# A change to a kernel

A Trainium2 kernel in raw Bass. Each change is traced through the code before it is run; then its result is given, and at the end why.

## The inputs

From the reference program:

~~~python
kernel_name = 'mk_vit_tower_d1_tok_img768_r4_4915f4'
~~~

The reference program's inputs, by name, type and shape:

~~~text
x: float32 [4, 3, 64, 64]
L0_tok_W0: float32 [64, 48]
L0_tok_b0: float32 [64]
L0_tok_W1: float32 [64, 192]
L0_tok_b1: float32 [64]
L0_tok_W2: float32 [64, 768]
L0_tok_b2: float32 [64]
L0_tok_Wf: float32 [192, 192]
L0_tok_bf: float32 [192]
L0_tok_idx0: int32 [4096]
L0_tok_idx1: int32 [1024]
L0_tok_idx2: int32 [256]
L0_attn_W_qkv: float32 [2304, 192]
L0_attn_W_out: float32 [192, 768]
L0_ffn_Wr: float32 [192, 8]
L0_ffn_w1: float32 [8, 192, 768]
L0_ffn_w3: float32 [8, 192, 768]
L0_ffn_w2: float32 [8, 768, 192]
L0_ffn_s1: float32 [192, 768]
L0_ffn_s3: float32 [192, 768]
L0_ffn_s2: float32 [768, 192]
~~~

## The kernel

This version passes the check below. Parts that the changes do not touch are left out, as marked.

~~~python
from contextlib import ExitStack
import numpy as np
import concourse.bass as bass
from concourse import mybir
ALU = mybir.AluOpType
ACT = mybir.ActivationFunctionType
AX = mybir.AxisListType
F32 = mybir.dt.float32
F32R = mybir.dt.float32r
I32 = mybir.dt.int32
P = 128
B = 4
CH = 3
GP = 16
EMB = 64
TOK = 256
N = B * TOK
# ... lines 18 to 24 stand in the diff
PAIRS = HEADS // 2
LOGIT_GAIN = 8.0
EXPERTS = 8
FF = 768
FM = FF // P
CAP = 320
CT = (P, P, CAP - 2 * P)
SLOTS = EXPERTS * CAP
# ... lines 33 to 43 stand in the diff
            return ctx.enter_context(nc.semaphore(name))
        def sb(name, shape, dt=F32, where=ctx):
            return where.enter_context(nc.sbuf_tensor(name, shape, dt))
        slots_in = nc.dram_tensor("slots_in", [SLOTS, RW], F32, kind="Internal").ap()
        bank = ctx.enter_context(nc.psum_tensor("bank", [P, 8, 512], F32))
        ident = sb("ident", [P, P])
# ... lines 50 to 68 stand in the diff
        hv = sb("hv", [P, NT])
        rstd = sb("rstd", [P, NT])
        nt1 = sb("nt1", [P, NT])
# ... lines 72 to 79 stand in the diff
        rowsum = sb("rowsum", [P, 2, 2], F32, early)
        rinv = sb("rinv", [P, 2, 2], F32, early)
        tok = ExitStack()
        idx0 = sb("idx0_s", [P, 2 * GP], I32, tok)
        idx1 = sb("idx1_s", [P, 8], I32, tok)
        idx2 = sb("idx2_s", [P, 2], I32, tok)
# ... lines 86 to 97 left out
        wft = sb("wft", [P, 2, D], F32, tok)
        x0t = sb("x0t", [GP * CH, 2, B, P], F32, tok)
        x1t = sb("x1t", [96, 2, B, 64], F32, tok)
        x2t = sb("x2t", [96, 8, B, 16], F32, tok)
        o1s = sb("o1s", [P, 2, EMB], F32, tok)
        o2s = sb("o2s", [EMB, EMB], F32, tok)
# ... lines 104 to 112 stand in the diff
        prob_t = sb("prob_t", [P, 2, 2, TOK], F32, early)
        ot = sb("ot", [P, PAIRS, TOK], F32, early)
# ... lines 115 to 122 stand in the diff
        slot = sb("slot", [P, 2, NT], I32, late)
        base = sb("base", [P, 2, NT], F32, late)
        oh = sb("oh", [P, 2, NT, EXPERTS], F32, late)
        big = [sb(f"rt{i}", [P, NT, EXPERTS], F32, late) for i in range(6)]
        sml = [sb(f"rs{i}", [P, NT], F32, late) for i in range(8)]
        ranking = ExitStack()
        oh_t = sb("oh_t", [P, 2, N], F32R, ranking)
        sc_hi = sb("sc_hi", [P, N], F32R, ranking)
        sc_lo = sb("sc_lo", [P, N], F32R, ranking)
        cmp = sb("cmp", [P, N], F32, ranking)
# ... lines 133 to 140 stand in the diff
        wqkv_in = sem("wqkv_in")
        wo_in = sem("wo_in")
        wr_in = sem("wr_in")
        w2s_in = sem("w2s_in")
        g2_in, g1_in = sem("g2_in"), sem("g1_in")
        g0_in = [sem("g0_in_half0"), sem("g0_in_half1")]
        raw_in = [sem("raw_in_0"), sem("raw_in_1")]
        w2e_in = [sem("w2e_in_0"), sem("w2e_in_1")]
        xd_in = [sem("xd_in_0"), sem("xd_in_1")]
        empty_ready = sem("empty_ready")
# ... lines 151 to 153 left out
        added = [sem("added_0"), sem("added_1")]
# ... lines 155 to 160 left out
        wq_split = sem("wq_split")
# ... lines 162 to 164 left out
        xt_hi_ready = sem("xt_hi_ready")
        xt_lo_ready = sem("xt_lo_ready")
        proj_done = sem("proj_done")
        q_ready = sem("q_ready")
        k_ready = sem("k_ready")
        vproj_done = sem("vproj_done")
# ... lines 171 to 177 left out
        pv_done = sem("pv_done")
        o_ready = sem("o_ready")
# ... lines 180 to 185 stand in the diff
        xs1_ready = sem("xs1_ready")
        x2t_done = sem("x2t_done")
        x2_hi_ready = sem("x2_hi_ready")
        x2_lo_ready = sem("x2_lo_ready")
        wr_split = sem("wr_split")
# ... lines 191 to 205 left out
        xd_hi_ready = sem("xd_hi_ready")
        xd_lo_ready = sem("xd_lo_ready")
        ye_done = sem("ye_done")
        ye_copied = sem("ye_copied")
# ... lines 210 to 214 left out
        X2_BANK = (6, 7, 6, 1)
        MSTEPS = [(c, m) for c in range(N // SHARED_CHUNK) for m in range(FM)]
        GROUPS = [(k, g) for k in range(2) for g in range(NT // 4)]
        block = ctx.enter_context(nc.Block())
        @block.sync
# ... lines 220 to 226 stand in the diff
                sp.dma_start(dst[:], ins[src]).then_inc(consts_in, 16)
            sp.dma_start(wr_raw[:], ins["wr"]).then_inc(wr_in, 16)
            sp.dma_start(raw_qkv, ins["wqkv"]).then_inc(wqkv_in, 16)
            sp.dma_start(wo[:], ins["wo"]).then_inc(wo_in, 16)
            sp.dma_start(w2s[:], ins["w2"][EXPERTS]).then_inc(w2s_in, 16)
            for e in range(2):
                sp.dma_start(w2e[:, e], ins["w2"][e]).then_inc(w2e_in[e], 16)
            sp.wait_ge(empty_ready, 2)
            rows = slots_in.rearrange("(q p r) d -> q p (r d)", p=P, r=INIT_ROWS)
            for q in range(SLOTS // (P * INIT_ROWS)):
                sp.dma_start(rows[q], empty[:].rearrange("p r d -> p (r d)")).then_inc(slots_empty, 16)
# ... lines 238 to 247 stand in the diff
            sp.wait_ge(scattered, 16 * 2 * NT)
            def load_slots(e, par):
# ... lines 250 to 266 stand in the diff
            pool.wait_ge(idx_in, 16 * 3)
            for j in range(2):
                nc.gpsimd.indirect_dma_start(out=g2[:, j, :], out_offset=None, in_=ins["x2"],
                                             in_offset=bass.IndirectOffsetOnAxis(ap=idx2[:, j:j + 1], axis=0)).then_inc(g2_in, 16)
            for j in range(8):
                nc.gpsimd.indirect_dma_start(out=g1[:, j, :], out_offset=None, in_=ins["x1"],
                                             in_offset=bass.IndirectOffsetOnAxis(ap=idx1[:, j:j + 1], axis=0)).then_inc(g1_in, 16)
            for half in range(2):
                for g in range(GP):
# ... lines 276 to 289 stand in the diff
            nc.gpsimd.memset(oh_t[:].bitcast(F32), 0.0).then_inc(late_zeroed, 1)
            pool.wait_ge(slots_empty, 16 * SLOTS // (P * INIT_ROWS))
            for i, (k, g) in enumerate(GROUPS):
                pool.wait_ge(slot_ready, i + 1)
                if k == 1 and g == 0:
                    pool.wait_ge(xs1_ready, 1)
                for t in range(4 * g, 4 * g + 4):
                    nc.gpsimd.indirect_dma_start(out=slots_in, out_offset=bass.IndirectOffsetOnAxis(ap=slot[:, k, t:t + 1], axis=0),
                                                 in_=xs[:, k, t, :], in_offset=None, bounds_check=SLOTS - 1,
                                                 oob_is_err=False).then_inc(scattered, 16)
            def add_rows(e, par, before=None):
                if before is not None:
                    pool.wait_ge(added[1 - par], before)
# ... lines 303 to 327 stand in the diff
            pool.wait_ge(added[1], 48 * EXPERTS // 2)
# ... lines 329 to 338 stand in the diff
                t = nc.tensor.transpose(bank[0:96, 0, b * P:(b + 1) * P], s2g[:, b], ident[:])
            t.then_inc(pe_tok, 1)
            pe.wait_ge(grouped, 2)
            for b in range(B):
                t = nc.tensor.transpose(bank[0:96, 1, b * P:(b + 1) * P], s1g[:, b], ident[:])
# ... lines 344 to 355 left out
            for half in range(2):
                mm(bank[0:EMB, 6 + half, :], o2s[:], i2m[:, half], start=True, stop=True).then_inc(pe_tok, 1)
# ... lines 358 to 361 left out
            for half in range(2):
# ... lines 363 to 370 left out
                for b in range(B):
                    dst = bank[:, (2, 6)[half] + b // 2, b % 2 * D:(b % 2 + 1) * D]
                    mm(dst, cat_a[:, half, b], wft[:, 0], start=True, stop=False)
                    t = mm(dst, cat_b[:, half, b], wft[0:EMB + 1, 1], start=False, stop=True)
                    if b == 1:
                        t.then_inc(fused, 1)
                t.then_inc(fused, 1)
            def turn_x(b):
# ... lines 379 to 392 stand in the diff
                if p == 0:
                    pe.wait_ge(xt_lo_ready, b + 1)
                project(p * P)
            def project_k(b, p):
                pe.wait_ge(q_ready, PAIRS * b + p + 1)
# ... lines 398 to 407 stand in the diff
                    pe.wait_ge(q_ready, PAIRS * b + hd // 2 + 1)
                    pe.wait_ge(k_ready, PAIRS * b + hd // 2 + 1)
# ... lines 410 to 425 left out
            def values(b, hd):
# ... lines 427 to 434 left out
                rows = slice(hd % 2 * DH, (hd % 2 + 1) * DH)
# ... lines 436 to 445 left out
            pe.wait_ge(wq_split, 2)
# ... lines 447 to 490 left out
            def turn_x2(q):
                pe.wait_ge(xn2_ready, 2 * q + 2)
                if q == 0:
                    pe.wait_ge(v_ready, 4 * B)
                if q == 2:
# ... lines 496 to 526 stand in the diff
            logits(range(NT - 2))
            shared_hidden(0)
# ... lines 529 to 547 left out
            for i in range(2 * NT):
# ... lines 549 to 554 left out
                for half in range(2):
                    dst = bank[:, b0 + half, :]
                    cols = slice(half * 512, (half + 1) * 512)
# ... lines 558 to 567 left out
            pe.wait_ge(hid_ready, len(MSTEPS))
# ... lines 569 to 575 left out
            def turn_slots(e, par, first=False):
                if first:
                    pe.wait_ge(ys_read, NT)
                else:
                    pe.wait_ge(xd_lo_ready, e)
# ... lines 581 to 587 stand in the diff
            def expert(e, par, last):
# ... lines 589 to 595 stand in the diff
                    turn_slots(e + 1, 1 - par)
                pe.wait_ge(w2e_in[par], 16 * (e_pair_now[0] + 1))
                pe.wait_ge(hid_ready, len(MSTEPS) + FM * e + FM)
                for s, rows in enumerate(CT):
                    if not (isinstance(e, int) and 3 * e + s < 2):
                        pe.wait_ge(ye_copied, 3 * e + s - 1)
                    for m in range(FM):
                        t = mm(bank[0:rows, 2 + (3 * par + s) % 2, 0:D], he[:, m, s * P:s * P + rows], w2e[:, par, m],
                               start=(m == 0), stop=(m == FM - 1))
                    t.then_inc(ye_done, 1)
# ... lines 606 to 618 left out
        def _(sc):
            fn = nc.scalar.activation
            def copied(step, *ops):
                sc.wait_ge(pe_tok, STEP[step])
                for x in ops:
                    last = x()
                last.then_inc(tok_copied, 1)
# ... lines 626 to 633 left out
            for half in range(2):
                copied(f"t0_{half}", lambda: fn(x0t[:, half].rearrange("p b t -> p (b t)"), bank[0:GP * CH, half, :], ACT.Copy))
                copied(f"a_{half}", lambda: fn(cat_a[:, half].rearrange("p b t -> p (b t)"), bank[:, 4 + half, :],
                                               ACT.Identity, bias=bcat[:, 0:1]))
                for q in range(2):
                    sc.wait_ge(fused, 2 * half + q + 1)
                    fn(h[:].rearrange("p (b i) d -> p i b d", i=2)[:, half, 2 * q:2 * q + 2],
# ... lines 641 to 647 stand in the diff
            def copy_v(n, side, sh, bk):
                sc.wait_ge(vproj_done, n)
                fn(v[:, sh, side * (INNER // 2):(side + 1) * (INNER // 2)], bank[:, bk, 0:INNER // 2], ACT.Copy).then_inc(v_ready, 1)
            def exps(b, hd):
                sc.wait_ge(max_ready, HEADS * b + hd + 1)
                for half in range(2):
                    last = fn(prob[:, hd % 2, half], bank[:, hd % 2, half * TOK:(half + 1) * TOK], ACT.Exp,
                              bias=negmax[:, hd % 2, half:half + 1], accum_out=rowsum[:, hd % 2, half:half + 1])
                last.then_inc(exp_done, 1)
            def copy_probs(b, hd):
# ... lines 658 to 661 left out
                fn(prob_t[:, hd % 2].rearrange("p s t -> p (s t)"), bank[:, 2 + hd % 2, :], ACT.Copy).then_inc(pt_ready, 1)
            def copy_o(b, p):
                sc.wait_ge(pv_done, HEADS * b + 2 * p + 2)
                fn(ot[:, p], bank[:, 5, 0:TOK], ACT.Copy).then_inc(o_ready, 1)
# ... lines 666 to 671 left out
            def image(b, last):
                for hd in range(HEADS):
# ... lines 674 to 685 left out
                    if hd == 7 and not last:
                        sc.wait_ge(proj_done, HEADS * (b + 1))
# ... lines 688 to 693 left out
                    if hd == 9 and not last:
                        sc.wait_ge(pv_done, HEADS * b + HEADS // 2)
                        copy_v(4 * b + 5, 0, 0, 7)
                    if hd == 10 and not last:
                        copy_v(4 * b + 6, 0, 1, 6)
# ... lines 699 to 705 stand in the diff
            def silu(n, m, w):
                sc.wait_ge(gu_done, n + 1)
                if not (isinstance(n, int) and n < 2):
                    sc.wait_ge(hid_ready, n - 1)
                fn(gate[:, m % 2, 0:w], bank[:, 4 + 2 * (m % 2), 0:w], ACT.Silu).then_inc(gate_ready, 1)
            for n in range(NPRE):
                silu(n, MSTEPS[n][1], SHARED_CHUNK)
# ... lines 713 to 719 stand in the diff
            sc.wait_ge(late_zeroed, 3)
            sc.wait_ge(sct_done, 1)
            fn(sc_hi[0:EXPERTS], bank[0:EXPERTS, 0:2, :].rearrange("p a c -> p (a c)"), ACT.Copy).then_inc(sct_copied, 1)
            sc.wait_ge(sct_done, 2)
            fn(oh_t[0:EXPERTS, 0], bank[0:EXPERTS, 2:4, :].rearrange("p a c -> p (a c)"), ACT.Copy).then_inc(sct_copied, 1)
            sc.wait_ge(sct_done, 3)
            fn(oh_t[0:EXPERTS, 1], bank[0:EXPERTS, 0:2, :].rearrange("p a c -> p (a c)"), ACT.Copy).then_inc(sct_copied, 1)
            for n in range(NPRE, len(MSTEPS)):
# ... lines 728 to 741 stand in the diff
                if not last:
                    split_slots(e + 1)
                copy_out(e, par, stored)
            split_slots(0)
            expert(0, 0, False)
# ... lines 747 to 753 left out
        def _(vec):
            ts, tt, stt = nc.vector.tensor_scalar, nc.vector.tensor_tensor, nc.vector.scalar_tensor_tensor
            steps = [0]
            offset = [0]
            def step(x):
                x.then_inc(dve, 1)
                steps[0] += 1
# ... lines 761 to 779 stand in the diff
                vec.wait_ge(landed, 16 * g)
                nc.vector.tensor_copy(dst.rearrange("p b (g c) -> p b g c", g=g),
                                      src.rearrange("p g (b c) -> p b g c", b=B)).then_inc(grouped, 1)
            regroup(1)
            regroup(2)
            def inv_std(m, a, n):
                cols = slice(a, a + n)
# ... lines 787 to 801 left out
            for q in range(2):
                vec.wait_ge(h_in, q + 1)
# ... lines 804 to 806 left out
            vec.wait_ge(h_in, 3)
            half_moments(1, (0,))
            inv_std(mv, B, 1)
            def normalize(b):
                for half in range(2):
# ... lines 812 to 822 stand in the diff
                nc.vector.tensor_copy(kz[0:DH, p % 2, 0], bank[0:DH, 4, 0:TOK])
                nc.vector.tensor_copy(kz[DH:P, p % 2, 1], bank[DH:P, 4, 0:TOK]).then_inc(k_ready, 1)
            def head_max(b, hd):
                vec.wait_ge(scores_done, HEADS * b + hd + 1)
                nc.vector.tensor_reduce(negmax[:, hd % 2], bank[:, hd % 2, :].rearrange("p (h s) -> p h s", h=2), AX.X, ALU.max,
                                        negate=True).then_inc(max_ready, 1)
            def head_norm(b, hd):
                vec.wait_ge(exp_done, HEADS * b + hd + 1)
# ... lines 831 to 838 left out
            vec.wait_ge(h_in, 4)
# ... lines 840 to 844 left out
            def image(b, last):
                for hd in range(HEADS):
# ... lines 847 to 859 left out
                    if hd == 5 and not last:
                        vec.wait_ge(xt_done, b + 1)
# ... lines 862 to 868 left out
                    if hd == 8 and last:
                        vec.wait_ge(proj_done, HEADS * B)
# ... lines 871 to 874 left out
                for half in range(2):
                    vec.wait_ge(oproj_done, 2 * b + half + 1)
                    ht = h[:, bass.ds(2 * b + half, 1)].rearrange("p o d -> p (o d)")
                    st = stats2[:, bass.ds(2 * b + half, 1)].rearrange("p o d -> p (o d)")
                    tt(ht, bank[:, 7 - half, 0:D], ht, ALU.add).then_inc(resid_done, 1)
# ... lines 880 to 890 stand in the diff
                per_image = HEADS + 2
# ... lines 892 to 901 left out
            def wide(x):
                return x.unsqueeze(2).to_broadcast([P, NT, EXPERTS])
            def mul_hidden(n, m, dst, w):
                vec.wait_ge(gate_ready, n + 1)
                tt(dst, gate[:, m % 2, 0:w], bank[:, 5 + 2 * (m % 2), 0:w], ALU.mult).then_inc(hid_ready, 1)
            done = [0]
            def shared_mul():
                n = done[0]
                if n < len(MSTEPS):
                    c, m = MSTEPS[n]
                    mul_hidden(n, m, hs[:, m, c * SHARED_CHUNK:(c + 1) * SHARED_CHUNK], SHARED_CHUNK)
                    done[0] += 1
# ... lines 914 to 921 stand in the diff
            ls, pr, key, tmp8, score = big[0][:], big[2][:], big[3][:], big[5][:], big[4][:]
            vec.wait_ge(logits_done, 1)
            lg = bank[:, 0, 0:NT * EXPERTS].rearrange("p (t e) -> p t e", t=NT)
            step(nc.vector.tensor_reduce(m1, lg, AX.X, ALU.max))
            tt(ls, lg, wide(m1), ALU.subtract).then_inc(lsh_ready, 1)
            vec.wait_ge(ex_ready, 1)
# ... lines 928 to 937 left out
            choose(0, pr, p1, i1)
            shared_mul()
            step(stt(pr, oh[:, 0], -2.0, pr, ALU.mult, ALU.add))
            choose(1, pr, p2, i2)
            shared_mul()
# ... lines 943 to 952 stand in the diff
            vec.wait_ge(topk_ready, 1)
            step(ts(base[:, 0], i1, float(CAP), None, ALU.mult))
            step(ts(base[:, 1], i2, float(CAP), None, ALU.mult))
            shared_mul()
            vec.wait_ge(late_zeroed, 3)
            vec.wait_ge(sct_copied, 1)
            tt(sc_lo[0:EXPERTS], bank[0:EXPERTS, 0:2, :].rearrange("p a c -> p (a c)"), sc_hi[0:EXPERTS].bitcast(F32),
               ALU.subtract).then_inc(sc_lo_ready, 1)
            n_group = 0
            for i in range(2 * NT):
# ... lines 963 to 969 stand in the diff
                if t:
                    step(ts(cmp[:, 0:t * P], rows[:, 0:t * P], own, None, ALU.is_ge, ALU.add, rk[:, k, t, 0:1]))
                step(ts(cmp[:, t * P:N], rows[:, t * P:N], own, None, ALU.is_gt, ALU.add, rk[:, k, t, 1:2]))
                stt(cmp[:, t * P:(t + 1) * P], rows[:, t * P:(t + 1) * P], own, tri[:], ALU.is_equal, ALU.mult,
# ... lines 974 to 976 left out
                if t % 4 == 3:
                    g = slice(t - 3, t + 1)
                    r, s = s1[:, g], m1[:, g]
                    vec.wait_ge(rank_read, i + 1)
# ... lines 981 to 983 left out
                    tt(slot[:, k, g], s, base[:, k, g], ALU.add).then_inc(slot_ready, 1)
                    n_group += 1
                    vec.wait_ge(slot_ready, n_group)
            while done[0] < len(MSTEPS):
                shared_mul()
# ... lines 989 to 1012 stand in the diff
    i0 = np.floor(pos).astype(np.int64)
    i1 = np.minimum(i0 + 1, n_in - 1)
    w = (pos - i0).astype(np.float32)
    m = np.zeros((n_in, n_out), np.float32)
    m[i0, np.arange(n_out)] += np.float32(1.0) - w
    m[i1, np.arange(n_out)] += w
    return m
def _layout(x, W0, b0, W1, b1, W2, b2, Wf, bf, idx0, idx1, idx2, Wqkv, Wout, Wr, w1, w3, w2, s1, s3, s2):
# ... lines 1021 to 1047 left out
    rows = np.arange(P * INIT_ROWS).reshape(P, INIT_ROWS)
    a["trash_no"] = (TRASH + rows % CAP).astype(np.int32)
    a["token_no"] = np.arange(N, dtype=np.int32).reshape(NT, P).T
# ... lines 1051 to 1061 stand in the diff
def kernel(x, L0_tok_W0, L0_tok_b0, L0_tok_W1, L0_tok_b1, L0_tok_W2, L0_tok_b2, L0_tok_Wf, L0_tok_bf,
           L0_tok_idx0, L0_tok_idx1, L0_tok_idx2, L0_attn_W_qkv, L0_attn_W_out, L0_ffn_Wr, L0_ffn_w1, L0_ffn_w3,
# ... lines 1064 to 1071 left out
    ins = {k: nc.dram_tensor(f"in_{k}", a.shape, mybir.dt.from_np(a.dtype), kind="ExternalInput").ap() for k, a in arrays.items()}
# ... lines 1073 to 1076 left out
~~~

## The check

Each version is built for the chip and then run in the instruction-level simulator with its race detector on. The run must end, and the outputs must be finite and agree with the reference within bounds. A version can fail by a data race, a semaphore race, a deadlock, NaN or inf, wrong values, a read of memory that it has not written, or a refusal by the build. The simulator fills memory that was never written with NaN and refuses most reads of bytes that still belong to an earlier tile.

## Change 1, to the kernel above

~~~diff
--- before.py
+++ after.py
@@ -18,7 +18,9 @@
 NT = N // P
 D = 192
 KC = 2
-KD = D // KC
+TAIL = D - P
+DW = P + 2 * TAIL
+PLANES = 3
 HEADS = 12
 DH = 64
 INNER = HEADS * DH
@@ -33,11 +35,11 @@
 DROPPED = 8192.0
 SHARED_CHUNK = 512
 RSQRT_START = float(0x5F3759DF)
-RW = D + 2
+RW = DW + 2
 INIT_ROWS = 5
 TRASH = N
 LN_EPS = 1e-5
-W13 = 2 * KC * FF
+W13 = 2 * FF
 def vit_tower(nc, ins, out):
     with ExitStack() as ctx:
         def sem(name):
@@ -50,19 +52,17 @@
         tri = sb("tri", [P, P])
         iota8 = sb("iota8", [P, NT, EXPERTS])
         h = sb("h", [P, NT, D])
-        raw = sb("raw", [P, 2, W13])
-        ws_hi = sb("ws_hi", [KD, W13], F32R)
-        ws_lo = sb("ws_lo", [KD, W13], F32R)
-        we_hi = sb("we_hi", [KD, 2, W13], F32R)
-        we_lo = sb("we_lo", [KD, 2, W13], F32R)
+        x2_lo = sb("x2_lo", [P, KC, N], F32R)
+        raw = sb("raw", [P, 2, KC * W13])
+        ws = sb("ws", [P, PLANES, W13], F32R)
+        we = sb("we", [P, 2, PLANES, W13], F32R)
         w2s = sb("w2s", [P, FM, D])
         w2e = sb("w2e", [P, 2, FM, D])
         empty = sb("empty", [P, INIT_ROWS, RW])
         token_no = sb("token_no", [P, NT], I32)
         trash_no = sb("trash_no", [P, INIT_ROWS], I32)
-        wr_raw = sb("wr_raw", [KD, KC, EXPERTS])
-        wr_hi = sb("wr_hi", [KD, KC, EXPERTS], F32R)
-        wr_lo = sb("wr_lo", [KD, KC, EXPERTS], F32R)
+        wr_raw = sb("wr_raw", [P, KC, EXPERTS])
+        wr = sb("wr", [P, PLANES, EXPERTS], F32R)
         stats = sb("stats", [P, NT, 6])
         mv = sb("mv", [P, NT, 2])
         ve = sb("ve", [P, NT])
@@ -72,8 +72,7 @@
         stats2 = sb("stats2", [P, NT, 6])
         mv2 = sb("mv2", [P, NT, 2])
         early = ExitStack()
-        wq_hi = sb("wq_hi", [KD, KC, 3 * INNER], F32R, early)
-        wq_lo = sb("wq_lo", [KD, KC, 3 * INNER], F32R, early)
+        wq = sb("wq", [P, PLANES, 3 * INNER], F32R, early)
         wo = sb("wo", [P, PAIRS, D], F32, early)
         kz = sb("kz", [P, 2, 2, TOK], F32, early)
         negmax = sb("negmax", [P, 2, 2], F32, early)
@@ -104,9 +103,9 @@
         cat_a = sb("cat_a", [P, 2, B, P], F32, tok)
         cat_b = sb("cat_b", [EMB + 1, 2, B, P], F32, tok)
         tok.close()
-        xn = sb("xn", [P, 2, D], F32, early)
-        xt_hi = sb("xt_hi", [KD, KC, TOK], F32R, early)
-        xt_lo = sb("xt_lo", [KD, KC, TOK], F32R, early)
+        xn = sb("xn", [P, 2, DW], F32, early)
+        xt_hi = sb("xt_hi", [P, KC, TOK], F32R, early)
+        xt_lo = sb("xt_lo", [P, KC, TOK], F32R, early)
         qt = sb("qt", [P, 2, TOK], F32, early)
         v = sb("v", [P, 2, INNER], F32, early)
         prob = sb("prob", [P, 2, 2, TOK], F32, early)
@@ -115,8 +114,7 @@
         early.close()
         late = ctx.enter_context(ExitStack())
         xs = sb("xs", [P, 2, NT, RW], F32, late)
-        x2_hi = sb("x2_hi", [KD, KC, N], F32R, late)
-        x2_lo = sb("x2_lo", [KD, KC, N], F32R, late)
+        x2_hi = sb("x2_hi", [P, KC, N], F32R, late)
         hs = sb("hs", [P, FM, N], F32, late)
         gate = sb("gate", [P, 2, 512], F32, late)
         rk = sb("rk", [P, 2, NT, 4], F32, late)
@@ -133,8 +131,9 @@
         ranking.close()
         he = sb("he", [P, FM, CAP], F32, late)
         xd = sb("xd", [P, 2, 3, RW], F32, late)
-        xd_hi = sb("xd_hi", [KD, KC, CAP], F32R, late)
-        xd_lo = sb("xd_lo", [KD, KC, CAP], F32R, late)
+        wn = sb("wn", [P, 2, 3, 2], F32, late)
+        xd_hi = sb("xd_hi", [P, KC, CAP], F32R, late)
+        xd_lo = sb("xd_lo", [P, KC, CAP], F32R, late)
         ye = sb("ye", [P, 2, 3, D], F32, late)
         consts_in = sem("consts_in")
         idx_in = sem("idx_in")
@@ -180,6 +179,7 @@
         oproj_done = sem("oproj_done")
         resid_done = sem("resid_done")
         pool_hi = sem("pool_hi")
+        pool_lo = sem("pool_lo")
         reg_waited = sem("reg_waited")
         raw_split = sem("raw_split")
         xn2_ready = sem("xn2_ready")
@@ -220,7 +220,7 @@
         def _(sp):
             for dst, src in ((idx2, "idx2"), (idx1, "idx1"), (idx0, "idx0")):
                 sp.dma_start(dst[:], ins[src]).then_inc(idx_in, 16)
-            raw_qkv = raw[0:KD].rearrange("p a c -> p (a c)")[:, 0:KC * 3 * INNER]
+            raw_qkv = raw[:].rearrange("p a c -> p (a c)")[:, 0:KC * 3 * INNER]
             for dst, src in ((ident, "ident"), (w2t, "w2t"), (w1t, "w1t"), (w0t, "w0t"), (i1m, "i1m"), (i2m, "i2m"),
                              (bcat, "bcat"), (wft, "wft"), (tri, "tri"), (iota8, "iota8"), (token_no, "token_no"),
                              (trash_no, "trash_no")):
@@ -238,10 +238,10 @@
             sp.dma_start(out[TRASH:TRASH + CAP].rearrange("(p r) d -> p r d", r=INIT_ROWS),
                          empty[0:CAP // INIT_ROWS, :, 0:D]).then_inc(out_base, 16)
             sp.wait_ge(wq_split, 2)
-            sp.dma_start(raw[0:KD, 0], ins["w13"][EXPERTS]).then_inc(raw_in[0], 16)
-            sp.dma_start(raw[0:KD, 1], ins["w13"][0]).then_inc(raw_in[1], 16)
+            sp.dma_start(raw[:, 0], ins["w13"][EXPERTS]).then_inc(raw_in[0], 16)
+            sp.dma_start(raw[:, 1], ins["w13"][0]).then_inc(raw_in[1], 16)
             sp.wait_ge(raw_split, 1)
-            sp.dma_start(raw[0:KD, 0], ins["w13"][1]).then_inc(raw_in[0], 16)
+            sp.dma_start(raw[:, 0], ins["w13"][1]).then_inc(raw_in[0], 16)
             for t in range(NT):
                 sp.wait_ge(ys_read, t + 1)
                 sp.dma_start(out[t * P:(t + 1) * P], h[:, t]).then_inc(out_base, 16)
@@ -250,17 +250,29 @@
                 full = slots_in[bass.ds(e * CAP, 2 * P), :].rearrange("(t p) d -> p t d", p=P)
                 sp.dma_start(xd[:, par, 0:2, :], full).then_inc(xd_in[par], 16)
                 sp.dma_start(xd[0:CT[2], par, 2, :], slots_in[bass.ds(e * CAP + 2 * P, CT[2]), :]).then_inc(xd_in[par], 16)
+            def load_up(e, par):
+                sp.wait_ge(raw_split, e + 2)
+                sp.dma_start(raw[:, 1 - par], ins["w13"][bass.ds(e + 2, 1)].rearrange("o p c -> (o p) c")).then_inc(raw_in[1 - par], 16)
+            def load_down(e, par):
+                sp.wait_ge(ye_done, 3 * e + 3)
+                sp.dma_start(w2e[:, par], ins["w2"][bass.ds(e + 2, 1)].rearrange("o p m d -> (o p) m d")).then_inc(w2e_in[par], 16)
             load_slots(0, 0)
             load_slots(1, 1)
-            with sp.Fori(0, EXPERTS // 2 - 1) as ee:
+            load_up(0, 0)
+            sp.wait_ge(xd_lo_ready, 1)
+            load_slots(2, 0)
+            load_up(1, 1)
+            load_down(0, 0)
+            sp.wait_ge(xd_lo_ready, 2)
+            load_slots(3, 1)
+            with sp.Fori(1, EXPERTS // 2 - 1) as ee:
                 for par in range(2):
                     e = 2 * ee + par
-                    sp.wait_ge(raw_split, e + 2)
-                    sp.dma_start(raw[0:KD, 1 - par], ins["w13"][bass.ds(e + 2, 1)].rearrange("o k c -> (o k) c")).then_inc(raw_in[1 - par], 16)
-                    sp.wait_ge(ye_done, 3 * e + 3)
-                    sp.dma_start(w2e[:, par], ins["w2"][bass.ds(e + 2, 1)].rearrange("o p m d -> (o p) m d")).then_inc(w2e_in[par], 16)
-                    sp.wait_ge(added[par], 48 * (ee + 1))
+                    load_up(e, par)
+                    load_down(e - 1, 1 - par)
+                    sp.wait_ge(xd_lo_ready, e + 1)
                     load_slots(e + 2, par)
+            load_down(EXPERTS - 3, 1)
         @block.gpsimd
         def _(pool):
             nc.gpsimd.memset(empty[:], 0.0).then_inc(empty_ready, 1)
@@ -276,14 +288,20 @@
                     c = half * GP + g
                     nc.gpsimd.indirect_dma_start(out=g0[:, half, g, :], out_offset=None, in_=ins["x0"],
                                                  in_offset=bass.IndirectOffsetOnAxis(ap=idx0[:, c:c + 1], axis=0)).then_inc(g0_in[half], 16)
-            def split(n, src, hi, lo):
+            def split(n, dst):
+                src = raw[:, n % 2]
                 pool.wait_ge(raw_in[n % 2], 16 * (n // 2 + 1))
-                nc.gpsimd.tensor_scalar(hi, src, 1.0, 0.0, ALU.mult, ALU.add).then_inc(pool_hi, 1)
+                nc.gpsimd.tensor_scalar(dst[:, 0:2].rearrange("p c n -> p (c n)"), src, 1.0, 0.0, ALU.mult, ALU.add).then_inc(pool_hi, 1)
                 pool.wait_ge(pool_hi, n + 1)
-                nc.gpsimd.tensor_tensor(lo, src, hi.bitcast(F32), ALU.subtract).then_inc(raw_split, 1)
-            split(0, raw[0:KD, 0], ws_hi[:], ws_lo[:])
-            split(1, raw[0:KD, 1], we_hi[:, 0], we_lo[:, 0])
-            split(2, raw[0:KD, 0], we_hi[:, 1], we_lo[:, 1])
+                nc.gpsimd.tensor_tensor(dst[:, 2], src[:, 0:W13], dst[:, 0].bitcast(F32), ALU.subtract).then_inc(pool_lo, 1)
+                pool.wait_ge(pool_lo, n + 1)
+                nc.gpsimd.tensor_tensor(dst[TAIL:P, 1], src[TAIL:P, W13:2 * W13], dst[TAIL:P, 1].bitcast(F32), ALU.subtract).then_inc(raw_split, 1)
+                pool.wait_ge(raw_split, n + 1)
+            for landed, n in ((g2_in, 2), (g1_in, 8), (g0_in[0], GP), (g0_in[1], GP)):
+                pool.wait_ge(landed, 16 * n)
+            split(0, ws[:])
+            split(1, we[:, 0])
+            split(2, we[:, 1])
             pool.wait_ge(resid_done, NT)
             nc.gpsimd.memset(sc_hi[:].bitcast(F32), 0.0).then_inc(late_zeroed, 1)
             nc.gpsimd.memset(sc_lo[:].bitcast(F32), 0.0).then_inc(late_zeroed, 1)
@@ -303,25 +321,23 @@
                 for s, rows in enumerate(CT):
                     pool.wait_ge(ye_copied, 3 * e + s + 1)
                     pool.sem_inc(reg_waited, 1)
-                    nc.gpsimd.indirect_dma_start(out=out, out_offset=bass.IndirectOffsetOnAxis(ap=xd[0:rows, par, s, D + 1:RW].bitcast(I32), axis=0),
+                    nc.gpsimd.indirect_dma_start(out=out, out_offset=bass.IndirectOffsetOnAxis(ap=wn[0:rows, par, s, 1:2].bitcast(I32), axis=0),
                                                  in_=ye[0:rows, par, s, :], in_offset=None,
                                                  compute_op=ALU.add).then_inc(added[par], 16)
-            def split_next(e, par, landed):
+            def next_hi(e, par, landed):
                 pool.wait_ge(raw_in[1 - par], 16 * landed)
                 pool.wait_ge(gu_done, len(MSTEPS) + FM * e + FM)
                 pool.sem_inc(reg_waited, 1)
-                nc.gpsimd.tensor_scalar(we_hi[:, par], raw[0:KD, 1 - par], 1.0, 0.0, ALU.mult, ALU.add).then_inc(pool_hi, 1)
-                pool.wait_ge(pool_hi, 3 + e + 1)
-                nc.gpsimd.tensor_tensor(we_lo[:, par], raw[0:KD, 1 - par], we_hi[:, par].bitcast(F32), ALU.subtract).then_inc(raw_split, 1)
-            split_next(0, 0, 2)
+                nc.gpsimd.tensor_scalar(we[:, par, 0:2].rearrange("p c n -> p (c n)"), raw[:, 1 - par], 1.0, 0.0, ALU.mult, ALU.add).then_inc(pool_hi, 1)
+            next_hi(0, 0, 2)
             pool.wait_ge(out_base, 16 * (NT + 1))
             add_rows(0, 0)
-            split_next(1, 1, 3)
+            next_hi(1, 1, 3)
             add_rows(1, 1, 48)
             with pool.Fori(1, EXPERTS // 2 - 1) as ee:
-                split_next(2 * ee, 0, ee + 2)
+                next_hi(2 * ee, 0, ee + 2)
                 add_rows(2 * ee, 0, 48 * ee)
-                split_next(2 * ee + 1, 1, ee + 3)
+                next_hi(2 * ee + 1, 1, ee + 3)
                 add_rows(2 * ee + 1, 1, 48 * (ee + 1))
             add_rows(EXPERTS - 2, 0, 48 * (EXPERTS // 2 - 1))
             add_rows(EXPERTS - 1, 1, 48 * EXPERTS // 2)
@@ -329,10 +345,18 @@
         @block.tensor
         def _(pe):
             mm = nc.tensor.matmul
-            def mm3(dst, a_hi, a_lo, b_hi, b_lo, start, stop):
-                mm(dst, a_lo, b_hi, start=start, stop=False)
-                mm(dst, a_hi, b_lo, start=False, stop=False)
-                return mm(dst, a_hi, b_hi, start=False, stop=stop)
+            def product(dst, w, x_hi, x_lo):
+                mm(dst, w[:, 2], x_hi[:, 0], start=True, stop=False)
+                mm(dst, w[:, 0], x_lo[:, 0], start=False, stop=False)
+                mm(dst, w[:, 1], x_lo[:, 1], start=False, stop=False)
+                mm(dst, w[:, 1], x_hi[:, 1], start=False, stop=False)
+                return mm(dst, w[:, 0], x_hi[:, 0], start=False, stop=True)
+            def product_by_token(dst, x_hi, x_lo, w):
+                mm(dst, x_hi[:, 0], w[:, 2], start=True, stop=False)
+                mm(dst, x_lo[:, 0], w[:, 0], start=False, stop=False)
+                mm(dst, x_lo[:, 1], w[:, 1], start=False, stop=False)
+                mm(dst, x_hi[:, 1], w[:, 1], start=False, stop=False)
+                return mm(dst, x_hi[:, 0], w[:, 0], start=False, stop=True)
             pe.wait_ge(consts_in, 16 * 12)
             pe.wait_ge(grouped, 1)
             for b in range(B):
@@ -379,14 +403,11 @@
                 pe.wait_ge(xn_ready, b + 1)
                 for c in range(KC):
                     for half in range(2):
-                        t = nc.tensor.transpose(bank[0:KD, 6, c * TOK + half * P:c * TOK + (half + 1) * P],
-                                                xn[:, half, c * KD:(c + 1) * KD], ident[:])
+                        t = nc.tensor.transpose(bank[:, 6, c * TOK + half * P:c * TOK + (half + 1) * P],
+                                                xn[:, half, c * P:(c + 1) * P], ident[:])
                 t.then_inc(xt_done, 1)
             def project(col):
-                for c in range(KC):
-                    t = mm3(bank[:, 4, 0:TOK], wq_hi[:, c, col:col + P], wq_lo[:, c, col:col + P],
-                            xt_hi[:, c], xt_lo[:, c], start=(c == 0), stop=(c == KC - 1))
-                t.then_inc(proj_done, 1)
+                product(bank[:, 4, 0:TOK], wq[:, :, col:col + P], xt_hi, xt_lo).then_inc(proj_done, 1)
             def project_q(b, p, first=False):
                 if not first:
                     pe.wait_ge(k_ready, PAIRS * b + p)
@@ -398,10 +419,8 @@
                 project(INNER + p * P)
             def project_v(side, sh, bk):
                 cols = slice(2 * INNER + side * (INNER // 2), 2 * INNER + (side + 1) * (INNER // 2))
-                for c in range(KC):
-                    t = mm3(bank[:, bk, 0:INNER // 2], xt_hi[:, c, sh * P:(sh + 1) * P], xt_lo[:, c, sh * P:(sh + 1) * P],
-                            wq_hi[:, c, cols], wq_lo[:, c, cols], start=(c == 0), stop=(c == KC - 1))
-                t.then_inc(vproj_done, 1)
+                rows = slice(sh * P, (sh + 1) * P)
+                product_by_token(bank[:, bk, 0:INNER // 2], xt_hi[:, :, rows], xt_lo[:, :, rows], wq[:, :, cols]).then_inc(vproj_done, 1)
             def scores(b, hd):
                 u = HEADS * b + hd
                 if hd % 2 == 0:
@@ -496,31 +515,28 @@
                     pe.wait_ge(x2_lo_ready, 1)
                 for c in range(KC):
                     for i in range(2):
-                        t = nc.tensor.transpose(bank[0:KD, X2_BANK[q], c * TOK + i * P:c * TOK + (i + 1) * P],
-                                                xs[:, 0, 2 * q + i, c * KD:(c + 1) * KD], ident[:])
+                        t = nc.tensor.transpose(bank[:, X2_BANK[q], c * TOK + i * P:c * TOK + (i + 1) * P],
+                                                xs[:, 0, 2 * q + i, c * P:(c + 1) * P], ident[:])
                 t.then_inc(x2t_done, 1)
             with pe.Fori(0, B - 1) as b:
                 image(b, False)
             image(B - 1, True)
             def logits(tiles):
                 for t in tiles:
-                    for c in range(KC):
-                        x = mm3(bank[:, 0, t * EXPERTS:(t + 1) * EXPERTS], x2_hi[:, c, t * P:(t + 1) * P],
-                                x2_lo[:, c, t * P:(t + 1) * P], wr_hi[:, c], wr_lo[:, c], start=(c == 0), stop=(c == KC - 1))
+                    rows = slice(t * P, (t + 1) * P)
+                    x = product_by_token(bank[:, 0, t * EXPERTS:(t + 1) * EXPERTS], x2_hi[:, :, rows], x2_lo[:, :, rows], wr)
                 return x
-            def hidden(n, w_hi, w_lo, m, x_hi, x_lo, cols, w):
+            def hidden(n, weights, m, x_hi, x_lo, cols, w):
                 pair = 4 + 2 * (m % 2)
                 if not (isinstance(n, int) and n < 2):
                     pe.wait_ge(hid_ready, n - 1)
                 for half in range(2):
-                    for c in range(KC):
-                        at = (half * KC + c) * FF + m * P
-                        t = mm3(bank[:, pair + half, 0:w], w_hi[:, at:at + P], w_lo[:, at:at + P],
-                                x_hi[:, c, cols], x_lo[:, c, cols], start=(c == 0), stop=(c == KC - 1))
+                    at = half * FF + m * P
+                    t = product(bank[:, pair + half, 0:w], weights[:, :, at:at + P], x_hi[:, :, cols], x_lo[:, :, cols])
                 t.then_inc(gu_done, 1)
             def shared_hidden(n):
                 c, m = MSTEPS[n]
-                hidden(n, ws_hi, ws_lo, m, x2_hi, x2_lo, slice(c * SHARED_CHUNK, (c + 1) * SHARED_CHUNK), SHARED_CHUNK)
+                hidden(n, ws, m, x2_hi, x2_lo, slice(c * SHARED_CHUNK, (c + 1) * SHARED_CHUNK), SHARED_CHUNK)
             pe.wait_ge(raw_split, 1)
             pe.wait_ge(wr_split, 2)
             pe.wait_ge(x2_lo_ready, 3)
@@ -581,7 +597,7 @@
                 pe.wait_ge(xd_in[par], 32 * (e // 2 + 1) if isinstance(e, int) else 32 * (e_pair[0] + 1))
                 for c in range(KC):
                     for s, rows in enumerate(CT):
-                        t = nc.tensor.transpose(bank[0:KD, c, s * P:s * P + rows], xd[0:rows, par, s, c * KD:(c + 1) * KD],
+                        t = nc.tensor.transpose(bank[:, c, s * P:s * P + rows], xd[0:rows, par, s, c * P:(c + 1) * P],
                                                 ident[0:rows, 0:rows])
                 t.then_inc(xdt_done, 1)
             e_pair = [0]
@@ -589,7 +605,7 @@
                 pe.wait_ge(xd_lo_ready, e + 1)
                 pe.wait_ge(raw_split, e + 2)
                 for m in range(FM):
-                    hidden(len(MSTEPS) + FM * e + m, we_hi[:, par], we_lo[:, par], m, xd_hi, xd_lo, slice(0, CAP), CAP)
+                    hidden(len(MSTEPS) + FM * e + m, we[:, par], m, xd_hi, xd_lo, slice(0, CAP), CAP)
                 if not last:
                     if par == 1:
                         e_pair[0] = e_pair[0] + 1
@@ -641,7 +657,7 @@
                        bank[:, (2, 6)[half] + q, 0:2 * D].rearrange("p (b d) -> p b d", b=2), ACT.Copy).then_inc(h_in, 1)
             def copy_x(b):
                 sc.wait_ge(xt_done, b + 1)
-                fn(xt_hi[:].rearrange("p c t -> p (c t)"), bank[0:KD, 6, :], ACT.Copy).then_inc(xt_hi_ready, 1)
+                fn(xt_hi[:].rearrange("p c t -> p (c t)"), bank[:, 6, :], ACT.Copy).then_inc(xt_hi_ready, 1)
             def copy_q(b, p):
                 sc.wait_ge(proj_done, HEADS * b + 2 * p + 1)
                 fn(qt[:, p % 2], bank[:, 4, 0:TOK], ACT.Copy, scale=LOGIT_GAIN).then_inc(q_ready, 1)
@@ -699,7 +715,7 @@
                 copy_o(b, PAIRS - 1)
             def copy_x2(q):
                 sc.wait_ge(x2t_done, q + 1)
-                fn(x2_hi[:, :, q * TOK:(q + 1) * TOK], bank[0:KD, X2_BANK[q], :].rearrange("p (c t) -> p c t", c=KC), ACT.Copy).then_inc(x2_hi_ready, 1)
+                fn(x2_hi[:, :, q * TOK:(q + 1) * TOK], bank[:, X2_BANK[q], :].rearrange("p (c t) -> p c t", c=KC), ACT.Copy).then_inc(x2_hi_ready, 1)
             with sc.Fori(0, B - 1) as b:
                 image(b, False)
             image(B - 1, True)
@@ -713,7 +729,7 @@
                 if n == 1:
                     copy_x2(3)
                     sc.wait_ge(xn2_ready, NT)
-                    fn(xs[:, 1, :, 0:D], xs[:, 0, :, 0:D], ACT.Copy).then_inc(xs1_ready, 1)
+                    fn(xs[:, 1, :, 0:DW], xs[:, 0, :, 0:DW], ACT.Copy).then_inc(xs1_ready, 1)
                 if n == 2:
                     sc.wait_ge(lsh_ready, 1)
                     fn(big[1][:], big[0][:], ACT.Exp).then_inc(ex_ready, 1)
@@ -728,14 +744,14 @@
                 silu(n, MSTEPS[n][1], SHARED_CHUNK)
             def split_slots(e):
                 sc.wait_ge(xdt_done, e + 1)
-                fn(xd_hi[:], bank[0:KD, 0:KC, 0:CAP], ACT.Copy).then_inc(xd_hi_ready, 1)
+                fn(xd_hi[:], bank[:, 0:KC, 0:CAP], ACT.Copy).then_inc(xd_hi_ready, 1)
             def copy_out(e, par, stored=None):
                 if stored is not None:
                     sc.wait_ge(added[par], stored)
                 for s, rows in enumerate(CT):
                     sc.wait_ge(ye_done, 3 * e + s + 1)
                     fn(ye[0:rows, par, s], bank[0:rows, 2 + (3 * par + s) % 2, 0:D], ACT.Copy,
-                       scale=xd[0:rows, par, s, D:D + 1]).then_inc(ye_copied, 1)
+                       scale=wn[0:rows, par, s, 0:1]).then_inc(ye_copied, 1)
             def expert(e, par, last, stored=None):
                 for m in range(FM):
                     silu(len(MSTEPS) + FM * e + m, m, CAP)
@@ -761,19 +777,21 @@
                 vec.wait_ge(dve, offset[0] + steps[0])
             nc.vector.memset(cat_b[EMB:EMB + 1].rearrange("p h b t -> p (h b t)"), 1.0)
             nc.vector.memset(kz[:].rearrange("p a b t -> p (a b t)"), 0.0).then_inc(early_zeroed, 1)
+            def split_lo(src, dst, cols, signal):
+                tt(dst[:, 2, cols], src[:, 0, cols], dst[:, 0, cols].bitcast(F32), ALU.subtract)
+                tt(dst[TAIL:P, 1, cols], src[TAIL:P, 1, cols], dst[TAIL:P, 1, cols].bitcast(F32), ALU.subtract).then_inc(signal, 1)
             vec.wait_ge(wr_in, 16)
-            nc.vector.tensor_copy(wr_hi[:], wr_raw[:]).then_inc(wr_split, 1)
+            nc.vector.tensor_copy(wr[:, 0:KC], wr_raw[:]).then_inc(wr_split, 1)
             vec.wait_ge(wr_split, 1)
-            tt(wr_lo[:], wr_raw[:], wr_hi[:].bitcast(F32), ALU.subtract).then_inc(wr_split, 1)
+            split_lo(wr_raw, wr, slice(0, EXPERTS), wr_split)
             vec.wait_ge(empty_ready, 1)
             vec.wait_ge(consts_in, 16 * 12)
-            nc.vector.tensor_copy(empty[:, :, D + 1].bitcast(I32), trash_no[:]).then_inc(empty_ready, 1)
-            raw_qkv = raw[0:KD].rearrange("p a c -> p (a c)")[:, 0:KC * 3 * INNER]
-            flat_hi = wq_hi[:].rearrange("p c n -> p (c n)")
+            nc.vector.tensor_copy(empty[:, :, DW + 1].bitcast(I32), trash_no[:]).then_inc(empty_ready, 1)
+            raw_qkv = raw[:].rearrange("p a c -> p (a c)")[:, 0:KC * 3 * INNER].rearrange("p (c n) -> p c n", c=KC)
             vec.wait_ge(wqkv_in, 16)
-            nc.vector.tensor_copy(flat_hi, raw_qkv).then_inc(wq_split, 1)
+            nc.vector.tensor_copy(wq[:, 0:KC], raw_qkv).then_inc(wq_split, 1)
             vec.wait_ge(wq_split, 1)
-            tt(wq_lo[:].rearrange("p c n -> p (c n)"), raw_qkv, flat_hi.bitcast(F32), ALU.subtract).then_inc(wq_split, 1)
+            split_lo(raw_qkv, wq, slice(0, 3 * INNER), wq_split)
             def regroup(n):
                 landed, dst, src, g = ((g2_in, s2g[:], g2[:], 2), (g1_in, s1g[:], g1[:], 8),
                                        (g0_in[0], s0[:, 0], g0[:, 0], GP), (g0_in[1], s0[:, 1], g0[:, 1], GP))[n - 1]
@@ -812,11 +830,12 @@
                     t = 2 * b + half
                     m = mv[:, bass.ds(half * B + b, 1), 0]
                     r = rstd[:, bass.ds(half * B + b, 1)]
-                    x = ts(xn[:, half], h[:, bass.ds(t, 1)].rearrange("p o d -> p (o d)"), m, r, ALU.subtract, ALU.mult)
+                    for to, cols in ((slice(0, D), slice(0, D)), (slice(D, DW), slice(P, D))):
+                        x = ts(xn[:, half, to], h[:, bass.ds(t, 1), cols].rearrange("p o d -> p (o d)"), m, r, ALU.subtract, ALU.mult)
                 x.then_inc(xn_ready, 1)
             def rest_x(b):
                 vec.wait_ge(xt_hi_ready, b + 1)
-                tt(xt_lo[:].rearrange("p c t -> p (c t)"), bank[0:KD, 6, :], xt_hi[:].rearrange("p c t -> p (c t)").bitcast(F32),
+                tt(xt_lo[:].rearrange("p c t -> p (c t)"), bank[:, 6, :], xt_hi[:].rearrange("p c t -> p (c t)").bitcast(F32),
                    ALU.subtract).then_inc(xt_lo_ready, 1)
             def copy_k(b, p):
                 vec.wait_ge(proj_done, HEADS * b + 2 * p + 2)
@@ -880,11 +899,12 @@
                     vec.wait_ge(resid_done, 2 * b + half + 1)
                     step(nc.vector.bn_stats(st, ht))
             def normalize_2(t):
-                ts(xs[:, 0, t, 0:D], h[:, t], mv2[:, t, 0:1], rstd[:, t:t + 1], ALU.subtract, ALU.mult).then_inc(xn2_ready, 1)
+                ts(xs[:, 0, t, 0:D], h[:, t], mv2[:, t, 0:1], rstd[:, t:t + 1], ALU.subtract, ALU.mult)
+                ts(xs[:, 0, t, D:DW], h[:, t, P:D], mv2[:, t, 0:1], rstd[:, t:t + 1], ALU.subtract, ALU.mult).then_inc(xn2_ready, 1)
             def rest_x2(q):
                 vec.wait_ge(x2_hi_ready, q + 1)
                 cols = slice(q * TOK, (q + 1) * TOK)
-                tt(x2_lo[:, :, cols], bank[0:KD, X2_BANK[q], :].rearrange("p (c t) -> p c t", c=KC), x2_hi[:, :, cols].bitcast(F32),
+                tt(x2_lo[:, :, cols], bank[:, X2_BANK[q], :].rearrange("p (c t) -> p c t", c=KC), x2_hi[:, :, cols].bitcast(F32),
                    ALU.subtract).then_inc(x2_lo_ready, 1)
             before = steps[0]
             with vec.Fori(0, B - 1) as b:
@@ -914,8 +934,8 @@
             shared_mul()
             shared_mul()
             rest_x2(3)
-            nc.vector.tensor_copy(xs[:, 0, :, D + 1].bitcast(I32), token_no[:])
-            nc.vector.tensor_copy(xs[:, 1, :, D + 1].bitcast(I32), token_no[:])
+            nc.vector.tensor_copy(xs[:, 0, :, DW + 1].bitcast(I32), token_no[:])
+            nc.vector.tensor_copy(xs[:, 1, :, DW + 1].bitcast(I32), token_no[:])
             step(nc.vector.memset(rk[:], 0.0))
             shared_mul()
             m1, s1, r1, i1, p1, p2, i2, tmp = [x[:] for x in sml]
@@ -943,10 +963,10 @@
             step(tt(tmp, p1, p2, ALU.add))
             step(ts(tmp, tmp, 1e-9, None, ALU.max))
             step(nc.vector.reciprocal(r1, tmp))
-            step(tt(xs[:, 0, :, D], p1, r1, ALU.mult))
-            step(tt(xs[:, 1, :, D], p2, r1, ALU.mult))
-            step(tt(score, oh[:, 0], wide(xs[:, 0, :, D]), ALU.mult))
-            step(tt(key, oh[:, 1], wide(xs[:, 1, :, D]), ALU.mult))
+            step(tt(xs[:, 0, :, DW], p1, r1, ALU.mult))
+            step(tt(xs[:, 1, :, DW], p2, r1, ALU.mult))
+            step(tt(score, oh[:, 0], wide(xs[:, 0, :, DW]), ALU.mult))
+            step(tt(key, oh[:, 1], wide(xs[:, 1, :, DW]), ALU.mult))
             step(tt(score, score, key, ALU.add))
             step(tt(tmp8, oh[:, 0], oh[:, 1], ALU.add))
             stt(score, tmp8, -1.0, score, ALU.add, ALU.add).then_inc(topk_ready, 1)
@@ -963,7 +983,7 @@
                 k, t = divmod(i, NT)
                 b0 = 2 - 2 * (i % 2)
                 rows = bank[:, b0:b0 + 2, :].rearrange("p a c -> p (a c)")
-                own = xs[:, k, t, D:D + 1]
+                own = xs[:, k, t, DW:DW + 1]
                 vec.wait_ge(rank_rows, i + 1)
                 if i:
                     vec.wait_ge(rank_read, i)
@@ -989,24 +1009,42 @@
             for t in range(NT):
                 vec.wait_ge(ys_done, t + 1)
                 tt(h[:, t], bank[:, t % 4, 0:D], h[:, t], ALU.add).then_inc(ys_read, 1)
-            def rest_slots(e):
+            def rest_slots(e, par, added_before=None):
                 vec.wait_ge(xd_hi_ready, e + 1)
-                tt(xd_lo[:], bank[0:KD, 0:KC, 0:CAP], xd_hi[:].bitcast(F32), ALU.subtract).then_inc(xd_lo_ready, 1)
-            def expert(e, last):
+                if added_before is not None:
+                    vec.wait_ge(added[par], added_before)
+                nc.vector.tensor_copy(wn[:, par, 0:2], xd[:, par, 0:2, DW:RW])
+                nc.vector.tensor_copy(wn[0:CT[2], par, 2], xd[0:CT[2], par, 2, DW:RW])
+                tt(xd_lo[:], bank[:, 0:KC, 0:CAP], xd_hi[:].bitcast(F32), ALU.subtract).then_inc(xd_lo_ready, 1)
+            def next_lo(e, par, m):
+                w = W13 // (FM // 2)
+                cols = slice(m // 2 * w, (m // 2 + 1) * w)
+                src, dst = raw[:, par].rearrange("p (c n) -> p c n", c=KC), we[:, 1 - par]
+                if m == 0:
+                    vec.wait_ge(pool_hi, e + 3)
+                if m % 2 == 0:
+                    tt(dst[:, 2, cols], src[:, 0, cols], dst[:, 0, cols].bitcast(F32), ALU.subtract)
+                else:
+                    x = tt(dst[TAIL:P, 1, cols], src[TAIL:P, 1, cols], dst[TAIL:P, 1, cols].bitcast(F32), ALU.subtract)
+                    if m == FM - 1:
+                        x.then_inc(raw_split, 1)
+            def expert(e, par, added_before=None, splits=True):
                 if not (isinstance(e, int) and e == 0):
                     vec.wait_ge(ye_done, 3 * e)
                 for m in range(FM):
                     mul_hidden(len(MSTEPS) + FM * e + m, m, he[:, m], CAP)
-                if not last:
-                    rest_slots(e + 1)
-            rest_slots(0)
-            expert(0, False)
-            expert(1, False)
+                    if splits:
+                        next_lo(e, par, m)
+                if not (isinstance(e, int) and e == EXPERTS - 1):
+                    rest_slots(e + 1, 1 - par, added_before)
+            rest_slots(0, 0)
+            expert(0, 0, splits=False)
+            expert(1, 1, 48)
             with vec.Fori(1, EXPERTS // 2 - 1) as ee:
-                expert(2 * ee, False)
-                expert(2 * ee + 1, False)
-            expert(EXPERTS - 2, False)
-            expert(EXPERTS - 1, True)
+                expert(2 * ee, 0, 48 * ee)
+                expert(2 * ee + 1, 1, 48 * (ee + 1))
+            expert(EXPERTS - 2, 0, 48 * (EXPERTS // 2 - 1))
+            expert(EXPERTS - 1, 1, splits=False)
 def _interp(n_in, n_out):
     pos = (np.arange(n_out, dtype=np.float32) + np.float32(0.5)) * np.float32(n_in / n_out) - np.float32(0.5)
     pos = np.clip(pos, 0.0, n_in - 1).astype(np.float32)
@@ -1051,11 +1089,14 @@
     a["ident"] = np.eye(P, dtype=np.float32)
     a["tri"] = np.tril(np.ones((P, P), np.float32), -1)
     a["iota8"] = np.broadcast_to(np.arange(EXPERTS, dtype=np.float32), (P, NT, EXPERTS))
-    a["wqkv"] = Wqkv.T.reshape(KC, KD, 3 * INNER).transpose(1, 0, 2).reshape(KD, KC * 3 * INNER)
+    def chunks(w):
+        tail = np.concatenate([w[..., P:, :], w[..., P:, :]], -2)
+        return np.stack([w[..., 0:P, :], tail], -2)
+    a["wqkv"] = chunks(Wqkv.T).reshape(P, KC * 3 * INNER)
     a["wo"] = Wout.T.reshape(PAIRS, P, D).transpose(1, 0, 2)
-    a["wr"] = Wr.reshape(KC, KD, EXPERTS).transpose(1, 0, 2)
-    up = np.stack([np.concatenate([w1, s1[None]]), np.concatenate([w3, s3[None]])], 1)
-    a["w13"] = up.reshape(EXPERTS + 1, 2, KC, KD, FF).transpose(0, 3, 1, 2, 4).reshape(EXPERTS + 1, KD, W13)
+    a["wr"] = chunks(Wr)
+    up = np.concatenate([np.concatenate([w1, s1[None]]), np.concatenate([w3, s3[None]])], 2)
+    a["w13"] = chunks(up).reshape(EXPERTS + 1, P, KC * W13)
     down = np.concatenate([w2, s2[None]])
     a["w2"] = down.reshape(EXPERTS + 1, FM, P, D).transpose(0, 2, 1, 3)
     return {k: np.ascontiguousarray(v) for k, v in a.items()}
~~~

### Trace

**Step 1. Hunks in order.**
- Constants: D=192, TAIL=64, DW=256, PLANES=3, RW=258, W13=1536.
- Persistent SBUF: `x2_lo` moves here; `raw` is [P,2,3072]; `ws`, `we`, `wr` have three planes.
- Early: `wq` has three planes, `xn` is 256 wide, `xt_*` has 128 rows. Late: `xs` is wider, `x2_hi` alone stays; `wn` is new.
- New semaphore `pool_lo`.
- SP: `load_up`, `load_down`; slot loads gate on `xd_lo_ready` instead of `added`.
- Pool: three-part `split`; `next_hi` does only the high part; scatter offsets come from `wn`.
- PE: five-matmul products and 128-row transposes into banks 0, 1, 6, 7.
- ACT: full-partition copies; scale from `wn`.
- DVE: `split_lo`, duplicated tail columns, `wn` copies, `next_lo`.
- Host: `chunks`.

**Step 2. Is the product the same sum?** `chunks` puts w rows 128..191 in both halves of chunk 1. After the split, plane 0 is hi(0..127), plane 2 is its rest, and plane 1 is hi(tail) on partitions 0-63 and lo(tail) on 64-127. The x tail is duplicated by `xs[:, 0, t, D:DW]` from `h[:, t, P:D]`, 64 columns each. `w[:, 1]` with `x_hi[:, 1]` gives whi·xhi + wlo·xhi; with `x_lo[:, 1]` it gives whi·xlo + wlo·xlo. Chunk 0 gets its usual three terms. Nothing is counted twice.

**Step 3. Host shapes.** `up` is [9,192,1536], w1 beside w3; `chunks` gives [9,128,2,1536], reshaped to [9,128,3072]. `at = half * FF + m * P` ends at 1536. `wqkv` is [128,4608], which fits in raw's 6144 elements. `wr` is [128,2,8]. All match their destinations.

**Step 4. Space.** Persistent: ws+we fall from 73728 to 55296 bytes, x2_lo adds 8192, empty adds 1280, wr saves 32: net -8992. Early: wq falls 36864 to 27648, xn adds 512. Late: xs adds 4096, x2_lo removes 8192; afterwards xd adds 1536 and wn 48. Every peak falls.

**Step 5. Does the shifted layout let late tensors hit live early ones?** wq covers early bytes 0-27648. xs covers 0-16512 and x2_hi 16512-24704, both inside wq. The printed gate before the second normalisation is `vec.wait_ge(proj_done, HEADS * B)`. What follows it is left out, but xs already lay over wq's V columns, and turn_x2 waits `v_ready, 4 * B`. hs covers 24704-49280, over wq's end, wo, kz, xn, xt, qt and v; gate covers 49280-53376, over v and prob. Their first writes follow gu_done 1, and PE issues that matmul after all image work; the Trainium skill's TensorE page says matmuls start and complete in program order. Pool's memsets of the ranking tensors reach prob_t and ot, but wait for `resid_done, NT`, after the last output projection. xd grows over sc_hi and sc_lo, but its load waits for all scatters, which need the last slot group. xn grows 512 bytes over the front of the tok area; the tensors there after the indices are left out.

**Step 6. First splits.** Pool split n copies both planes, waits pool_hi n+1, writes plane 2, waits pool_lo n+1, then subtracts in place on partitions 64-127. Each dependent step has a completion wait, as the skill's GPSIMD page requires where another core's data is involved. DVE `split_lo` follows wr_split 1 or wq_split 1; its two subtracts are independent, and the second's increment comes last in a FIFO engine. Both inputs of the tail subtract start at partition 64, so the different-quadrant hang does not apply.

**Step 7. raw_split with two incrementers: can a wait be met wrongly?** Pool makes values 1..3 and waits 3. DVE's first increment is in expert 1, after `pool_hi >= 4`, which next_hi(0) makes later. e=1 gives 4, e=6 gives 9. PE expert e waits e+2: 2, 3, 4, ..., 9 for e=7. Counts agree and are ordered.

**Step 8. Weight buffers by hand.** load_up(0,0) after raw_split 2 puts w13[2] in raw[:,1], raw_in[1]=32; next_hi(0,0,2) writes we[:,0] after gu_done 18. DVE expert(1,1) reads raw[:,1] and writes we[:,0]. load_up(1,1) puts w13[3] in raw[:,0], raw_in[0]=48, matched by landed=3; DVE expert 2 waits pool_hi 5. Middle e=3: load_up waits raw_split 5, raw_in[0]=64, next_hi(3,1,4) matches. Last: e=5 loads w13[7]; next_hi(5) makes pool_hi 9; DVE expert 6 waits 9. Columns: w=512, m//2 = 0,1,2 cover 1536 for plane 2 on even m and the tail on odd m. From e=2 on, reloading raw waits for the DVE increment, after both readers.

**Step 9. load_down.** Indices run 0, then 1..4 in the loop, then 5: w2[2]..w2[7]. Each waits for ye_done 3e+3 on that buffer.

**Step 10. May xd be reloaded while rows are still being added?** Offset and scale now come from wn. load_slots(2,0) waits xd_lo_ready 1. That increment follows PE's transpose through xd_hi_ready and, in DVE order, both wn copies. Loop e=2 waits 3 before loading slots 4. xd_in cannot mix, since PE's wait precedes that increment.

**Step 11. Is wn reused safely?** rest_slots(2,0,48) waits added[0] 48; rest_slots(3,1,48) added[1] 48; rest_slots(4,0,96); last rest_slots(7,1,144), experts 1, 3, 5. added follows ye_copied, so ACT's scale read is also done. Pool waits for the other parity's earlier total before its next set, so 48 cannot be met by expert 2's DMAs. First reads follow xd_lo_ready through PE. Block 2 copies 64 rows and 64 are read. The index bits pass through an fp32 copy as subnormals; the Trainium skill's DVE operand page treats subnormal patterns as usable in the ALU, though it does not state this copy's case.

**Step 12. A cycle?** DVE expert e, m=0 needs next_hi(e-1), hence add_rows(e-2), gu_done of e-1 and load_up(e-1), which needs raw_split e+1, made in expert e-1. Its end needs add_rows(e-1), hence copy_out(e-1), which ACT queues before expert e's silu and PE feeds before expert e's hidden work. SP's load_down(e-1) needs only ye_done 3e. No edge points forward.

**Step 13. PSUM.** Transposes now fill quadrant 3 of banks 0, 1, 6, 7 too. The printed neighbours that reach that quadrant use all partitions under the same waits. Columns 0..319 of both chunks are written before `bank[:, 0:KC, 0:CAP]` is read.

**Step 14. Weighing.** No fault follows from the printed lines. The riskiest new access is the early reload of xd beside wn, closed by `sp.wait_ge(xd_lo_ready, e + 1)` and `vec.wait_ge(added[par], added_before)`. Residual risk lies in the aliasing under omitted lines and the subnormal index copy. A pass is expected.

Verdict before the run: it passes the check (chance of passing: 83 in 100).

### Result

The version passed the check.

## Why change 1 passed

A near version failed with a data race:

~~~text
RaceCondition: Serialization hazard (Pool instruction with Q7 core 4 reading SBUF partitions 64-79 then Pool instruction with Q7 core 0 reading SBUF partitions 64-79): the earlier instruction completes at semaphore $106 >= 32 and engine Pool has only waited for $106 >= 0 when the current instruction issues; two Q7 cores both reading, or both writing, the same 16 SBUF partitions at the same time can corrupt data and hang the Pool engine (seen on trn2 hardware). Make the Pool engine wait for the earlier instruction's completion before it issues the current one.
Earlier instruction:
[cut]
~~~

From that version to this one:

~~~diff
--- before.py
+++ after.py
@@ -53,4 +53,5 @@
         iota8 = sb("iota8", [P, NT, EXPERTS])
         h = sb("h", [P, NT, D])
+        x2_lo = sb("x2_lo", [P, KC, N], F32R)
         raw = sb("raw", [P, 2, KC * W13])
         ws = sb("ws", [P, PLANES, W13], F32R)
@@ -115,5 +116,4 @@
         xs = sb("xs", [P, 2, NT, RW], F32, late)
         x2_hi = sb("x2_hi", [P, KC, N], F32R, late)
-        x2_lo = sb("x2_lo", [P, KC, N], F32R, late)
         hs = sb("hs", [P, FM, N], F32, late)
         gate = sb("gate", [P, 2, 512], F32, late)
@@ -180,4 +180,5 @@
         resid_done = sem("resid_done")
         pool_hi = sem("pool_hi")
+        pool_lo = sem("pool_lo")
         reg_waited = sem("reg_waited")
         raw_split = sem("raw_split")
@@ -293,6 +294,10 @@
                 nc.gpsimd.tensor_scalar(dst[:, 0:2].rearrange("p c n -> p (c n)"), src, 1.0, 0.0, ALU.mult, ALU.add).then_inc(pool_hi, 1)
                 pool.wait_ge(pool_hi, n + 1)
-                nc.gpsimd.tensor_tensor(dst[:, 2], src[:, 0:W13], dst[:, 0].bitcast(F32), ALU.subtract)
+                nc.gpsimd.tensor_tensor(dst[:, 2], src[:, 0:W13], dst[:, 0].bitcast(F32), ALU.subtract).then_inc(pool_lo, 1)
+                pool.wait_ge(pool_lo, n + 1)
                 nc.gpsimd.tensor_tensor(dst[TAIL:P, 1], src[TAIL:P, W13:2 * W13], dst[TAIL:P, 1].bitcast(F32), ALU.subtract).then_inc(raw_split, 1)
+                pool.wait_ge(raw_split, n + 1)
+            for landed, n in ((g2_in, 2), (g1_in, 8), (g0_in[0], GP), (g0_in[1], GP)):
+                pool.wait_ge(landed, 16 * n)
             split(0, ws[:])
             split(1, we[:, 0])
~~~

The riskiest place is Pool's tail subtract on `dst[TAIL:P, 1]`. Its operands start at partition 64. Q7 cores are counted from an operand's start partition, so core 0 reads partitions 64-79, where core 4 reads in an instruction that starts at 0. The message states the rule: two cores must not both read, or both write, the same 16 partitions at once, and Pool must wait for completion between them.

The near version lacked two waits inside `split` and the four gather waits of the loop before it. Its message names an earlier instruction that completes at semaphore 32, with Pool having waited for 0. Only an instruction that starts at partition 64, the tail subtract, has core 0 reading partitions 64-79. The printed Pool code before it steps a semaphore by 16 only in the gathers, so the earlier instruction is the second gather on `g2_in`, `g1_in` or one of the two `g0_in`; the cut text does not show which. The loop `for landed, n in ((g2_in, 2), ...)` makes Pool wait for every gather before the first split.

`pool.wait_ge(pool_lo, n + 1)` separates the full-width plane 2 subtract from the tail. `pool.wait_ge(raw_split, n + 1)` separates the tail from the next full-width instruction. Those two pairs would probably be refused as well; not run. In later experts `next_hi` has no shifted operand, because `next_lo` does the tail on DVE.

`x2_lo` also moved between the versions, but the message does not touch it.

On a chip. No chip run of this version is shown, and a pass in the simulator leaves that open.

The trace in hindsight. The forecast was right, but it missed the real risk. Step 6 treats the Pool waits as data dependencies: "Each dependent step has a completion wait". The tail subtract does not read plane 2. Its `pool_lo` wait is there for the shifted core map, which the step never tests, and no step examines the gather waits.

Step 12 is false in "needs raw_split e+1, made in expert e-1". DVE expert x makes raw_split x+3 for x from 1 to 6, so from e=3 on e+1 comes from expert e-2; for e=3 the value 4 comes from expert 1. There is still no cycle.

Step 5 rested partly on left-out lines. The pass clears its aliasing doubt and step 11's index-copy doubt in the simulator only.

To carry over. When a GPSIMD compute instruction is given operands that start at a partition other than 0, check that Pool waits for completion between it and each other Pool instruction, gathers included, where different cores in the two both read, or both write, the same 16 partitions.
